# A change to a kernel

A Trainium2 kernel in raw Bass. Each change is traced through the code before it is run; then its result is given, and at the end why.

## The inputs

From the reference program:

~~~python
kernel_name = 'mk_xattn_ffn_d1_seqx_r8_a1cd44'
~~~

The reference program's inputs, by name, type and shape:

~~~text
x: float32 [8, 128, 128]
ctx_2048: float32 [8, 120, 256]
mask_BxS2_if0: int32 [8, 120]
L0_xattn_W_in: float32 [128, 128]
L0_xattn_b_in: float32 [128]
L0_xattn_g_res: float32 [128]
L0_xattn_g_init: float32 [256]
L0_ffn_Wr: float32 [8, 128]
L0_ffn_Wg: float32 [8, 512, 128]
L0_ffn_Wu: float32 [8, 512, 128]
L0_ffn_Wd: float32 [8, 128, 512]
~~~

## The kernel

This version passes the check below. Parts that the changes do not touch are left out, as marked.

~~~python
from contextlib import ExitStack
import numpy as np
import concourse.bass as bass
from concourse import mybir
ALU = mybir.AluOpType
ACT = mybir.ActivationFunctionType
F32 = mybir.dt.float32
F32R = mybir.dt.float32r
BF16 = mybir.dt.bfloat16
F16 = mybir.dt.float16
I32 = mybir.dt.int32
AX_X = mybir.AxisListType.X
P = 128
B = 8
S = 128
D = 128
CW = 256
PL = 120
E = 8
F = 512
FC = F // P
HALVES = 2
HB = B // HALVES
HT = HB * S
T = B * S
TOP = 2
KB = TOP * B
NT = (TOP * T + E * (P - 1)) // P
DIRECT = 2
LATE = 3
PARTS = 3
MORE = T // P - 1
RING = 4
LN_EPS = 1e-5
RMS_EPS = 1e-5
F32_EPS = float(np.finfo(np.float32).eps)
LOW = -3.0e38
WARM = (4, 9, 4)
A_WIN, A_GINIT, A_ROUTER, A_GRES, A_ALL = 0, 128, 256, 264, 265
C_DESC, C_STEP, C_TILE, C_COL, C_CODE, C_BASE, C_SKIP, C_ROW, C_ALL = 0, 8, 15, 38, 166, 182, 190, 198, 199
def build(nc, x_rows, ctx_rows, mask_t, params, decays, consts, bias, w_gate_up, w_down, out):
    with ExitStack() as stack:
        def sb(name, shape, dt=F32):
            return stack.enter_context(nc.sbuf_tensor(name, shape, dt))
        def psum(name):
            return stack.enter_context(nc.psum_tensor(name, [P, 512], F32))
        def sem(name):
            return stack.enter_context(nc.semaphore(name))
        tok_d = nc.dram_tensor("tok_d", [T, D], F32).ap()
        y_d = nc.dram_tensor("y_d", [TOP * T, D], F32).ap()
        ps_g = [psum(f"ps_g{i}") for i in range(2)]
        ps_u = [psum(f"ps_u{i}") for i in range(2)]
        ps_x = [psum(f"ps_x{i}") for i in range(2)]
        ps_out = [psum(f"ps_out{i}") for i in range(2)]
# ... lines 55 to 110 left out
        both = sb("both", [P, B, E], BF16)
# ... lines 112 to 141 left out
        tok = sb("tok", [P, NT, D])
        tok_t = sb("tok_t", [P, 3, P])
        relu_g = sb("relu_g", [P, 2, F])
        hid_t = sb("hid_t", [P, 2, F])
        y_sb = sb("y_sb", [P, NT, D])
        y_back = sb("y_back", [P, TOP, B, D])
        ctx_sq = y_back[:].rearrange("p k b d -> p (k b d)")
        y_first = x_h
        y_second = xr
        o_sb = x_sb
        zeros = sb("zeros", [P, 512])
        token_i = sb("token_i", [P, B, S], I32)
        token_id = sb("token_id", [P, B * S])
        no_slot = sb("no_slot", [P, LATE])
        late_id = sb("late_id", [P, LATE])
        slot_token = sb("slot_token", [P, LATE, B * S])
        late_weight = sb("late_weight", [P, KB, LATE])
        rest1 = sb("rest1", [P, KB, LATE])
        rest2 = sb("rest2", [P, KB, LATE])
        weight_part = sb("weight_part", [P, KB, PARTS, LATE], BF16)
        slot_weight = sb("slot_weight", [P, LATE])
        desc = con[:, C_DESC:C_DESC + E].rearrange("p (a e) -> p a e", a=1).to_broadcast([P, B, E])
        x_in = [sem(f"x_in{i}") for i in range(2)]
        ctx_half = [sem(f"ctx_half{i}") for i in range(2)]
        par_in = sem("par_in")
        decay_in = sem("decay_in")
        con_in = sem("con_in")
        mask_in = sem("mask_in")
        bias_in = sem("bias_in")
        down_in = sem("down_in")
        ring_in = [sem(f"ring_in{i}") for i in range(RING)]
# ... lines 173 to 175 left out
        first_done = sem("first_done")
        y_in = [sem(f"y_in{h}") for h in range(HALVES)]
        stored = sem("stored")
        dve_step = sem("dve_step")
        pool_step = sem("pool_step")
        ident_ready = sem("ident_ready")
# ... lines 182 to 229 left out
        expert_ready = sem("expert_ready")
        weight_ready = sem("weight_ready")
        tokt_ps = sem("tokt_ps")
        tokt_ready = sem("tokt_ready")
        g_done = sem("g_done")
        u_done = sem("u_done")
        relu_done = sem("relu_done")
        hid_done = sem("hid_done")
        y_done = sem("y_done")
        y_ready = sem("y_ready")
        token_ready = sem("token_ready")
        zero_ready = sem("zero_ready")
        y_zeroed = sem("y_zeroed")
        part_ready = sem("part_ready")
        slot_weight_ps = sem("slot_weight_ps")
        slot_weight_ready = sem("slot_weight_ready")
        slot_token_ready = sem("slot_token_ready")
        late_ps = sem("late_ps")
        second_ready = sem("second_ready")
        out_ready = sem("out_ready")
        def cols(h):
            return slice(h * HT, (h + 1) * HT)
        def seqs(h):
            return slice(h * HB, (h + 1) * HB)
        block = stack.enter_context(nc.Block())
        @block.sync
        def _(sp):
            cv = ctx_rows.rearrange("p (b c) -> p b c", b=B)
            xv = x_rows.rearrange("s (b d) -> s b d", b=B)
            sp.dma_start(mask_i[:], mask_t).then_inc(mask_in, 16)
            for h in range(HALVES):
                sp.dma_start(ctx_sb[:, seqs(h), :], cv[:, seqs(h), :]).then_inc(ctx_half[h], 16)
            for h in range(HALVES):
                sp.dma_start(x_sb[:, seqs(h), :], xv[:, seqs(h), :]).then_inc(x_in[h], 16)
            sp.dma_start(con[:], consts).then_inc(con_in, 16)
            sp.dma_start(patch[PL:PL + 1, :, :].rearrange("a b d -> a (b d)"), bias).then_inc(bias_in, 16)
            sp.wait_ge(pick_ready, 1)
            sp.dma_start(wd_all[:].rearrange("p e n -> p (e n)"), w_down).then_inc(down_in, 16)
            for j in range(RING):
                sp.dma_start(w_ring[:, j, :], w_gate_up[j, :, :]).then_inc(ring_in[j], 16)
            tv = tok_d.rearrange("(s b) d -> s b d", b=B)
            for h in range(HALVES):
                sp.wait_ge(xr_ready, h + 1)
                sp.dma_start(tv[:, seqs(h), :], xr[:, seqs(h), :]).then_inc(tok_stored, 16)
            for j in range(RING, E):
                sp.wait_ge(u_done, j - RING + 1)
                sp.dma_start(w_ring[:, j % RING, :], w_gate_up[j, :, :]).then_inc(ring_in[j % RING], 16)
            sp.wait_ge(zero_ready, 1)
            zv = y_d.rearrange("(c p r) d -> c p (r d)", c=4, p=P)
            for c in range(4):
                sp.dma_start(zv[c, :, :], zeros[:]).then_inc(y_zeroed, 16)
            sp.wait_ge(expert_ready, 1)
            for j in range(E, NT):
                e = sp.value_load(expert_of[j:j + 1, 0:1], min_val=0, max_val=E - 1)
                sp.wait_ge(u_done, j - RING + 1)
                sp.dma_start(w_ring[:, j % RING, :], w_gate_up[bass.ds(e, 1), :, :].rearrange("a p n -> p (a n)")
                             ).then_inc(ring_in[j % RING], 16)
            yv = y_d.rearrange("(k s b) d -> k s b d", k=TOP, b=B)
            sp.wait_ge(put_done, 16 * (NT - LATE))
            for h in range(HALVES):
                sp.dma_start(y_back[:, :, seqs(h), :].rearrange("p k b d -> p k (b d)"),
                             yv[:, :, seqs(h), :].rearrange("k s b d -> s k (b d)")).then_inc(y_in[h], 16)
            ov = out.rearrange("s (b d) -> s b d", b=B)
            for h in range(HALVES):
                sp.wait_ge(out_ready, h + 1)
                sp.dma_start(ov[:, seqs(h), :], o_sb[:, seqs(h), :]).then_inc(stored, 16)
            sp.wait_ge(stored, 16 * HALVES)
        @block.gpsimd
        def _(pool):
            steps = [0]
            def chain(ins):
                steps[0] += 1
                ins.then_inc(pool_step, 1)
                pool.wait_ge(pool_step, steps[0])
            nc.gpsimd.memset(half_neg[:], -0.5)
            nc.gpsimd.memset(no_row[:], 0)
            chain(nc.gpsimd.memset(ones[:], 1.0))
            nc.gpsimd.affine_select(out=tri[:], in_=ones[0:PL, 0:PL], compare_op=ALU.is_ge, fill=0.0, base=0,
                                    pattern=[[1, PL]], channel_multiplier=-1).then_inc(tri_ready, 1)
            nc.gpsimd.affine_select(out=ident[:], in_=ones[:], compare_op=ALU.is_equal, fill=0.0, base=0,
                                    pattern=[[-1, P]], channel_multiplier=1).then_inc(ident_ready, 1)
            nc.gpsimd.iota(t1_i[:], pattern=[[1, S]], base=1, channel_multiplier=0)
            nc.gpsimd.iota(p1_i[:], pattern=[[0, 1]], base=1, channel_multiplier=1).then_inc(iota_ready, 1)
            pool.wait_ge(zeros_ready, 2)
            nc.gpsimd.memset(seq_cols[:].rearrange("p b m -> p (b m)")[:, 0:B * B:B + 1], 1.0)
            nc.gpsimd.affine_select(out=seq_rows[:], in_=seq_rows[:], compare_op=ALU.not_equal, fill=1.0, base=0,
                                    pattern=[[-1, B], [0, PL]], channel_multiplier=1).then_inc(seq_ready, 1)
            pool.wait_ge(ident_ready, 1)
            nc.gpsimd.tensor_scalar(centre[:], ident[:], 1.0, -1.0 / D, ALU.mult, ALU.add)
            pool.wait_ge(par_in, 16)
            nc.gpsimd.tensor_tensor(w_in_g[:], par[:, A_WIN:A_WIN + D],
                                    par[:, A_GRES:A_GRES + 1].to_broadcast([P, D]), ALU.mult).then_inc(win_ready, 1)
            chain(nc.gpsimd.memset(ones_b[:], 1.0))
            nc.gpsimd.affine_select(out=tri_b[:], in_=ones_b[:], compare_op=ALU.is_ge, fill=0.0, base=0,
                                    pattern=[[1, P]], channel_multiplier=-1).then_inc(trib_ready, 1)
            def scale_patches(h):
                pool.wait_ge(ctx_half[h], 16)
                nc.gpsimd.tensor_tensor(patch[0:PL, seqs(h), :], ctx_sb[0:PL, seqs(h), 0:D],
                                        par[0:PL, A_GINIT:A_GINIT + D].rearrange("p (a d) -> p a d", a=1
                                                                                 ).to_broadcast([PL, HB, D]),
                                        ALU.mult).then_inc(patch_ready, 1)
            def patch_rms(h):
                pool.wait_ge(ss_ready, HB * (h + 1))
                chain(nc.gpsimd.tensor_scalar(ctx_ms[:, seqs(h)], ctx_ss[:, seqs(h)], 1.0 / CW, RMS_EPS,
                                              ALU.mult, ALU.add))
                nc.gpsimd.tensor_tensor(ctx_rms[:, seqs(h)], ctx_ms[:, seqs(h)], half_neg[0:PL, 0:HB], ALU.pow
                                        ).then_inc(rms_ready, 1)
            for h in range(HALVES):
                scale_patches(h)
                patch_rms(h)
            for h in range(HALVES):
                pool.wait_ge(var_ready, h + 1)
                nc.gpsimd.tensor_tensor(rstd[:, 0, seqs(h)], var_e[:, 0, seqs(h)], half_neg[:, 0:HB], ALU.pow
                                        ).then_inc(rstd_ready, 1)
            pool.wait_ge(var_ready, 2 * HALVES)
            nc.gpsimd.tensor_tensor(rstd[:, 1, :], var_e[:, 1, :], half_neg[:], ALU.pow).then_inc(rstd_ready, 1)
            pool.wait_ge(rstd_ready, HALVES + 1)
            nc.gpsimd.tensor_tensor(shift[:], mean_n[:], rstd[:, 1, :], ALU.mult).then_inc(shift_ready, 1)
            nc.gpsimd.iota(token_i[:], pattern=[[1, B], [B, S]], base=0, channel_multiplier=0).then_inc(token_ready, 1)
            nc.gpsimd.indirect_dma_start(
                out=tok[:, 0, :], out_offset=None, in_=x_rows.rearrange("s (b d) -> (s b) d", b=B),
                in_offset=bass.IndirectOffsetOnAxis(ap=no_row[:, 0:1], axis=0),
                bounds_check=T - 1, oob_is_err=False).then_inc(first_done, 16)
            pool.wait_ge(get_ready, 1)
            pool.wait_ge(tok_stored, 16 * HALVES)
            pool.wait_ge(first_done, 16)
            for j in range(DIRECT, NT):
                nc.gpsimd.indirect_dma_start(
                    out=tok[:, j, :], out_offset=None, in_=tok_d,
                    in_offset=bass.IndirectOffsetOnAxis(ap=get_at[:, j:j + 1], axis=0),
                    bounds_check=T - 1, oob_is_err=False).then_inc(tok_in[j], 16)
            pool.wait_ge(y_zeroed, 64)
            for j in range(NT - LATE):
                pool.wait_ge(y_ready, j + 1)
                nc.gpsimd.indirect_dma_start(
                    out=y_d, out_offset=bass.IndirectOffsetOnAxis(ap=put_at[:, j:j + 1], axis=0),
                    in_=y_sb[:, j, :], in_offset=None,
                    bounds_check=TOP * T - 1, oob_is_err=False).then_inc(put_done, 16)
        @block.scalar
        def _(act):
            act.dma_start(par[:], params).then_inc(par_in, 16)
            act.dma_start(decay[:], decays).then_inc(decay_in, 16)
            def squares(h):
                act.wait_ge(ctx_half[h], 16)
                for b in range(h * HB, (h + 1) * HB):
                    nc.scalar.activation(ctx_sq[0:PL, b * CW:(b + 1) * CW], ctx_sb[0:PL, b, :], ACT.Square, accum_out=ctx_ss[:, b:b + 1]
                                         ).then_inc(ss_ready, 1)
            act.wait_ge(winc_ps, 1)
            nc.scalar.activation(w_in_c[:], ps_out[1][:, 0:D], ACT.Copy).then_inc(winc_ready, 1)
            act.wait_ge(rtc_ps, 1)
            nc.scalar.activation(w_rt_c[:], ps_out[0][:, 0:E], ACT.Copy).then_inc(rtc_ready, 1)
            def copy_xt(h):
                act.wait_ge(xt_ps, h + 1)
                nc.scalar.activation(x_t[:, cols(h)], ps_x[h][:], ACT.Copy).then_inc(xt_ready, 1)
            act.wait_ge(decay_in, 16)
            nc.scalar.activation(decay_hi[:], decay[0:PL, 0:PL], ACT.Copy).then_inc(decay_ready, 1)
            squares(0)
            squares(1)
            copy_xt(0)
            def scale_mix(h):
                act.wait_ge(rms_ready, h + 1)
                act.wait_ge(mix_ps, h + 1)
                for j in range(HB):
                    b = h * HB + j
                    last = nc.scalar.activation(mix[0:PL, b, :], ps_u[h][0:PL, j * S:(j + 1) * S], ACT.Copy,
                                                scale=ctx_rms[:, b:b + 1])
                last.then_inc(mix_ready, 1)
            scale_mix(0)
            copy_xt(1)
            scale_mix(1)
            for h in range(HALVES):
                act.wait_ge(x1t_ps, h + 1)
                nc.scalar.activation(x1_t[:, cols(h)], ps_g[h][:], ACT.Copy).then_inc(x1t_ready, 1)
            act.wait_ge(shift_ready, 1)
            for h in range(HALVES):
                for b in range(h * HB, (h + 1) * HB):
                    last = nc.scalar.activation(xr[:, b, :], x1[:, b, :], ACT.Identity, bias=shift[:, b:b + 1],
                                                scale=rstd[:, 1, b:b + 1])
                last.then_inc(xr_ready, 1)
            def relu(j):
                act.wait_ge(g_done, j + 1)
                if j >= 2:
                    act.wait_ge(hid_done, j - 1)
                nc.scalar.activation(relu_g[:, j % 2, :], ps_g[j % 2][:], ACT.Relu).then_inc(relu_done, 1)
            act.wait_ge(first_ready, 1)
            for b in range(B):
                last = nc.scalar.activation(rank_off[:, b, :], t1[:], ACT.Square, bias=first_rank[:, b, 1:2], scale=-1.0)
            last.then_inc(off_ready, 1)
            act.wait_ge(off_ready, 1)
            nc.scalar.activation(pick_slot[:, 1], rank_off[:], ACT.Relu, bias=1.0, scale=-1.0
                                 ).then_inc(slot_ready[1], 1)
            relu(0)
            act.wait_ge(lgm_ready, 1)
            for b in range(B):
                nc.scalar.activation(ex[:, b, :], lgm[:, b, :], ACT.Exp, scale=rstd[:, 1, b:b + 1],
                                     accum_out=z_all[:, b:b + 1]).then_inc(ex_ready, 1)
            def copy_y(j):
                act.wait_ge(y_done, j + 1)
                if j < NT - LATE:
                    nc.scalar.activation(y_sb[:, j, :], ps_out[1][:, 0:D], ACT.Copy).then_inc(y_ready, 1)
                else:
                    at = j - (NT - LATE)
                    act.wait_ge(slot_weight_ready, 1)
                    nc.scalar.activation(y_sb[:, j, :], ps_out[1][:, 0:D], ACT.Copy, scale=slot_weight[:, at:at + 1]
                                         ).then_inc(y_ready, 1)
            for j in range(NT):
                if j + 1 < NT:
                    relu(j + 1)
                copy_y(j)
            act.wait_ge(weight_ready, 1)
            for h in range(HALVES):
                act.wait_ge(y_in[h], 16)
                for b in range(h * HB, (h + 1) * HB):
                    last = nc.scalar.activation(y_second[:, b, :], y_back[:, 1, b, :], ACT.Copy,
                                                scale=weight[:, 1, b:b + 1])
                last.then_inc(second_ready, 1)
        @block.vector
        def _(dve):
            steps = [0]
            def step(ins):
                steps[0] += 1
                ins.then_inc(dve_step, 1)
                return steps[0]
            def chain(ins):
                dve.wait_ge(dve_step, step(ins))
            def row_stats(src, stage, h):
                for j in range(h * HB, (h + 1) * HB):
                    last = nc.vector.bn_stats(stats[:, stage, j, :], src[:, j, :])
                return step(last)
            def moments(stage, h, stats_at):
                dve.wait_ge(dve_step, stats_at)
                for j in range(h * HB, (h + 1) * HB):
                    last = nc.vector.bn_aggr(mv[:, stage, j, :], stats[:, stage, j, :])
                chain(last)
                scale, offset = (1.0 + RMS_EPS, RMS_EPS * LN_EPS) if stage == 0 else (1.0, LN_EPS)
                if stage == 1:
                    nc.vector.tensor_scalar(mean_n[:, seqs(h)], mv[:, stage, seqs(h), 0], -1.0, None, ALU.mult)
                nc.vector.tensor_scalar(var_e[:, stage, seqs(h)], mv[:, stage, seqs(h), 1], scale, offset,
                                        ALU.mult, ALU.add).then_inc(var_ready, 1)
            nc.vector.memset(seq_cols[:], 0.0).then_inc(zeros_ready, 1)
            nc.vector.memset(seq_rows[:], 0.0).then_inc(zeros_ready, 1)
# ... lines 471 to 473 left out
            nc.vector.tensor_copy(t1[:], t1_i[:])
            step(nc.vector.tensor_copy(p1[:], p1_i[:]))
            dve.wait_ge(mask_in, 16)
            nc.vector.tensor_copy(mask_f[:], mask_i[:]).then_inc(maskf_ready, 1)
            dve.wait_ge(csum_ready, 1)
            chain(nc.vector.tensor_scalar(wrap[:], ps_u[0][0:PL, 0:B], 0.5, float(S), ALU.is_lt, ALU.mult))
            chain(nc.vector.tensor_tensor(bpos[:], ps_u[0][0:PL, 0:B], wrap[:], ALU.add))
            for h in range(HALVES):
                nc.vector.tensor_tensor(hit[:, seqs(h), :],
                                        t1[0:PL, :].rearrange("p (a t) -> p a t", a=1).to_broadcast([PL, HB, S]),
                                        bpos[:, seqs(h)].rearrange("p (b a) -> p b a", a=1).to_broadcast([PL, HB, S]),
                                        ALU.is_equal).then_inc(hit_ready, 1)
            dve.wait_ge(count_ready, 1)
# ... lines 487 to 499 left out
            def add_projection(h):
                dve.wait_ge(rstd_ready, h + 1)
                dve.wait_ge(proj_ps, h + 1)
                for j in range(HB):
                    b = h * HB + j
                    last = nc.vector.scalar_tensor_tensor(x_h[:, b, :], ps_g[h][:, j * D:(j + 1) * D],
                                                          rstd[:, 0, b:b + 1], x_sb[:, b, :], ALU.mult, ALU.add)
                last.then_inc(xh_ready, 1)
            def add_depooled(h):
                dve.wait_ge(depool_ps, h + 1)
                dve.wait_ge(xh_ready, h + 1)
                nc.vector.tensor_tensor(x1[:, seqs(h), :], x_h[:, seqs(h), :],
                                        ps_x[h][:].rearrange("p (b d) -> p b d", b=HB), ALU.add
                                        ).then_inc(x1_ready, 1)
                dve.wait_ge(x1_ready, h + 1)
# ... lines 515 to 524 left out
            def wide(v):
                return v.rearrange("p (b a) -> p b a", a=1).to_broadcast([P, B, E])
            logits = ps_x[1][:, 0:B * E].rearrange("p (b e) -> p b e", b=B)
            dve.wait_ge(logits_ps, 1)
            chain(nc.vector.reduce_max(top[:, 0, :], logits, AX_X))
            nc.vector.tensor_tensor(lgm[:], logits, wide(top[:, 0, :]), ALU.subtract).then_inc(lgm_ready, 1)
            dve.wait_ge(lgm_ready, 1)
            chain(nc.vector.scalar_tensor_tensor(tie[:, 0], lgm[:], 0.0, desc, ALU.is_equal, ALU.mult))
# ... lines 533 to 539 left out
            chain(nc.vector.tensor_tensor(sel[:, 1], desc, wide(tie_m[:, 1, :]), ALU.is_equal))
            nc.vector.tensor_tensor(both[:], sel[:, 0], sel[:, 1], ALU.add).then_inc(both_ready, 1)
            def copy_tokt(j):
                dve.wait_ge(tokt_ps, j + 1)
                if j >= 3:
                    dve.wait_ge(u_done, j - 2)
                src = ps_x[1][:, j * P:(j + 1) * P] if j < DIRECT else ps_out[0][:, 0:P]
                nc.vector.tensor_copy(tok_t[:, j % 3, :], src).then_inc(tokt_ready, 1)
# ... lines 548 to 556 left out
            def match_rank(e):
                nc.vector.tensor_tensor(
                    pick_slot[:, e], t1[:].rearrange("p (a t) -> p a t", a=1).to_broadcast([P, B, P]),
                    first_rank[:, :, e:e + 1].to_broadcast([P, B, P]), ALU.is_equal).then_inc(slot_ready[e], 1)
# ... lines 561 to 572 left out
            behind_at = step(nc.vector.scalar_tensor_tensor(
                behind[:], rank, float(P), skip[:].rearrange("p (a e) -> p a e", a=1).to_broadcast([P, B, E]),
                ALU.is_gt, ALU.mult))
            dve.wait_ge(dve_step, behind_at)
            at = step(nc.vector.tensor_tensor(place[:], base_rank[:], behind[:], ALU.add))
            dve.wait_ge(dve_step, at)
            at = step(nc.vector.tensor_tensor(
                place_k[:].rearrange("p k b e -> p k (b e)"), sel[:].rearrange("p k b e -> p k (b e)"),
                place[:].rearrange("p (a b) e -> p a (b e)", a=1).to_broadcast([P, TOP, B * E]), ALU.mult))
            dve.wait_ge(dve_step, past_at)
            with nc.allow_low_precision(reason="whole numbers below 2**4, summed in float32"):
                nc.vector.reduce_sum(expert_of[:], past[:], AX_X).then_inc(expert_ready, 1)
            dve.wait_ge(dve_step, at)
            with nc.allow_low_precision(reason="whole numbers below 2**12, summed in float32"):
                chain(nc.vector.reduce_sum(slot[:], place_k[:].rearrange("p k b e -> p (k b) e"), AX_X))
            nc.vector.tensor_scalar(slot_row[:], slot[:], P - 1, None, ALU.bitwise_and)
            at = step(nc.vector.tensor_scalar(slot_tile[:], slot[:], 7, None, ALU.arith_shift_right))
            copy_tokt(0)
            dve.wait_ge(dve_step, at)
            chain(nc.vector.tensor_tensor(
                in_tile[:], con[:, C_TILE:C_TILE + NT].rearrange("p (a j) -> p a j", a=1).to_broadcast([P, KB, NT]),
# ... lines 594 to 605 left out
            dve.wait_ge(code_ps, 1)
            chain(nc.vector.tensor_scalar(put_at[:], ps_x[0][:, 0:NT], float(TOP * T), None, ALU.add))
            nc.vector.tensor_scalar(get_at[:], put_at[:], T - 1, None, ALU.bitwise_and).then_inc(get_ready, 1)
            def hidden(j):
                dve.wait_ge(relu_done, j + 1)
                dve.wait_ge(u_done, j + 1)
                if j >= 2:
                    dve.wait_ge(y_done, j - 1)
                nc.vector.tensor_tensor(hid_t[:, j % 2, :], relu_g[:, j % 2, :], ps_u[j % 2][:], ALU.mult
                                        ).then_inc(hid_done, 1)
            def weigh_choices():
                dve.wait_ge(ex_ready, B)
                chain(nc.vector.tensor_tensor(ex_at2[:], ex[:], sel[:, 1], ALU.mult))
                chain(nc.vector.reduce_sum(ex2[:], ex_at2[:], AX_X))
                chain(nc.vector.tensor_scalar(den1[:], z_all[:], F32_EPS, 1.0, ALU.mult, ALU.add))
                chain(nc.vector.tensor_tensor(den[:], den1[:], ex2[:], ALU.add))
                chain(nc.vector.reciprocal(weight[:, 0, :], den[:]))
                nc.vector.tensor_tensor(weight[:, 1, :], ex2[:], weight[:, 0, :], ALU.mult).then_inc(weight_ready, 1)
            def split_weights():
                late = slice(NT - LATE, NT)
                dve.wait_ge(weight_ready, 1)
                chain(nc.vector.tensor_tensor(
                    late_weight[:], in_tile[:, :, late],
                    weight[:].rearrange("p k (b a) -> p (k b) a", a=1).to_broadcast([P, KB, LATE]), ALU.mult))
                chain(nc.vector.tensor_copy(weight_part[:, :, 0, :], late_weight[:]))
                chain(nc.vector.tensor_tensor(rest1[:], late_weight[:], weight_part[:, :, 0, :], ALU.subtract))
                chain(nc.vector.tensor_copy(weight_part[:, :, 1, :], rest1[:]))
                chain(nc.vector.tensor_tensor(rest2[:], rest1[:], weight_part[:, :, 1, :], ALU.subtract))
                nc.vector.tensor_copy(weight_part[:, :, 2, :], rest2[:]).then_inc(part_ready, 1)
            def late_slots():
                late = slice(NT - LATE, NT)
                dve.wait_ge(token_ready, 1)
                at = step(nc.vector.tensor_copy(token_id[:], token_i[:].rearrange("p b s -> p (b s)")))
                chain(nc.vector.tensor_scalar(no_slot[:], put_at[:, late], float(TOP * T), float(T), ALU.is_ge, ALU.mult))
                chain(nc.vector.tensor_tensor(late_id[:], no_slot[:], get_at[:, late], ALU.add))
                dve.wait_ge(dve_step, at)
            def match_tokens(at):
                nc.vector.tensor_scalar(slot_token[:, at, :], token_id[:], late_id[:, at:at + 1], None, ALU.is_equal
                                        ).then_inc(slot_token_ready, 1)
            def sum_parts():
                dve.wait_ge(slot_weight_ps, 1)
                nc.vector.reduce_sum(slot_weight[:], ps_x[0][:, 0:PARTS * LATE].rearrange("p (c j) -> p j c", c=PARTS),
                                     AX_X).then_inc(slot_weight_ready, 1)
            hidden(0)
            for e in range(2, DIRECT):
                match_rank(e)
            for j in range(NT):
                if j + 2 == DIRECT:
                    hidden(j + 1)
                if j + 2 < NT:
                    copy_tokt(j + 2)
                if j + 2 != DIRECT and j + 1 < NT:
                    hidden(j + 1)
                if j == 3:
                    weigh_choices()
                if j == 4:
                    split_weights()
                if j == 5:
                    late_slots()
                if j == 7:
                    sum_parts()
                if 8 <= j < 8 + LATE:
                    match_tokens(j - 8)
            for h in range(HALVES):
                dve.wait_ge(y_in[h], 16)
                for b in range(h * HB, (h + 1) * HB):
                    last = nc.vector.scalar_tensor_tensor(y_first[:, b, :], y_back[:, 0, b, :], weight[:, 0, b:b + 1],
                                                          x1[:, b, :], ALU.mult, ALU.add)
            chain(last)
            for h in range(HALVES):
                dve.wait_ge(second_ready, h + 1)
                at = step(nc.vector.tensor_tensor(y_back[:, 0, seqs(h), :], y_first[:, seqs(h), :],
                                                  y_second[:, seqs(h), :], ALU.add))
            dve.wait_ge(dve_step, at)
            for h in range(HALVES):
                dve.wait_ge(late_ps, h + 1)
                nc.vector.tensor_tensor(o_sb[:, seqs(h), :], y_back[:, 0, seqs(h), :],
                                        ps_x[h][:].rearrange("p (b d) -> p b d", b=HB), ALU.add).then_inc(out_ready, 1)
        @block.tensor
        def _(pe):
            def transpose_half(src, dst, h, done):
                for j in range(HB):
                    last = nc.tensor.transpose(dst[:, j * S:(j + 1) * S], src[:, h * HB + j, :], ident[:])
                last.then_inc(done, 1)
            pe.wait_ge(tri_ready, 1)
            pe.wait_ge(maskf_ready, 1)
            nc.tensor.matmul(ps_u[0][0:PL, 0:B], tri[:], mask_f[:], start=True, stop=True).then_inc(csum_ready, 1)
            pe.wait_ge(par_in, 16)
            pe.wait_ge(win_ready, 1)
            nc.tensor.matmul(ps_out[1][:, 0:D], centre[:], w_in_g[:], start=True, stop=True).then_inc(winc_ps, 1)
            nc.tensor.matmul(ps_out[0][:, 0:E], centre[:], par[:, A_ROUTER:A_ROUTER + E], start=True, stop=True
                             ).then_inc(rtc_ps, 1)
            pe.wait_ge(seq_ready, 1)
            for b in range(B):
                pe.wait_ge(hit_ready, b // HB + 1)
                last = nc.tensor.matmul(ps_u[1][0:B, 0:S], seq_cols[:, b, :], hit[:, b, :],
                                        start=(b == 0), stop=(b == B - 1))
            last.then_inc(count_ready, 1)
            def turn_x(h):
                pe.wait_ge(x_in[h], 16)
                transpose_half(x_sb, ps_x[h], h, xt_ps)
            def mix_decays(h):
                pe.wait_ge(decay_ready, 2)
                pe.wait_ge(pick_ready, h + 1)
                nc.tensor.matmul(ps_u[h][0:PL, :], decay_hi[:], pick[:, cols(h)], start=True, stop=False)
                nc.tensor.matmul(ps_u[h][0:PL, :], decay_lo[:], pick[:, cols(h)], start=False, stop=True
                                 ).then_inc(mix_ps, 1)
            def project(h):
                pe.wait_ge(xt_ready, h + 1)
                for j in range(HB):
                    b = h * HB + j
                    last = nc.tensor.matmul(ps_g[h][:, j * D:(j + 1) * D], x_t[:, b * S:(b + 1) * S], w_in_c[:],
                                            start=True, stop=True)
                last.then_inc(proj_ps, 1)
            pe.wait_ge(winc_ready, 1)
# ... lines 721 to 741 left out
            def keep_clock(n):
                for _ in range(n):
                    nc.tensor.matmul(ps_u[1][0:PL, :], hit[:, 0, 0:PL], hit[:, 0:HB, :], start=True, stop=True)
# ... lines 745 to 768 left out
            def number_slots():
                pe.wait_ge(code_ready, 1)
                for q in range(KB):
                    pe.wait_ge(row_ready, q // B + 1)
                    last = nc.tensor.matmul(ps_x[0][:, 0:NT], in_row[:, q, :], code_tile[:, q, :], start=(q == 0),
                                            stop=(q == KB - 1))
                last.then_inc(code_ps, 1)
            def next_tokens(j):
                if j >= 1:
                    pe.wait_ge(tokt_ready, j)
                if j < DIRECT:
                    pe.wait_ge(slot_ready[j], 1)
                    for b in range(B):
                        last = nc.tensor.matmul(ps_x[1][:, j * P:(j + 1) * P], xr[:, b, :], pick_slot[:, j, b, :],
                                                start=(b == 0), stop=(b == B - 1))
                else:
                    pe.wait_ge(tok_in[j], 16)
                    last = nc.tensor.transpose(ps_out[0][:, 0:P], tok[:, j, :], ident[:])
                last.then_inc(tokt_ps, 1)
            def expert_at(j):
                return pe.value_load(expert_of[j:j + 1, 0:1], min_val=0, max_val=E - 1)
            def gate_up(j):
# ... lines 791 to 794 left out
                for c in range(FC):
                    last = nc.tensor.matmul(ps_g[j % 2][:, c * P:(c + 1) * P],
                                            w_ring[:, j % RING, c * P:(c + 1) * P], tok_t[:, j % 3, :],
                                            start=True, stop=True)
                last.then_inc(g_done, 1)
                if j >= 2:
                    pe.wait_ge(hid_done, j - 1)
                for c in range(FC):
                    last = nc.tensor.matmul(ps_u[j % 2][:, c * P:(c + 1) * P],
                                            w_ring[:, j % RING, F + c * P:F + (c + 1) * P], tok_t[:, j % 3, :],
                                            start=True, stop=True)
                last.then_inc(u_done, 1)
            def down(j):
                if j == E:
                    pe.wait_ge(expert_ready, 1)
                e = j if j < E else expert_at(j)
                wd = wd_all[:, bass.ds(e, 1), :].rearrange("p a n -> p (a n)")
                pe.wait_ge(hid_done, j + 1)
                if j >= 1:
                    pe.wait_ge(y_ready, j)
                for c in range(FC):
                    last = nc.tensor.matmul(ps_out[1][:, 0:D], hid_t[:, j % 2, c * P:(c + 1) * P],
                                            wd[:, c * D:(c + 1) * D], start=(c == 0), stop=(c == FC - 1))
                last.then_inc(y_done, 1)
            pe.wait_ge(xr_ready, HALVES)
            next_tokens(0)
            gate_up(0)
            next_tokens(1)
            number_slots()
            pe.wait_ge(down_in, 16)
            def weigh_slots():
                pe.wait_ge(part_ready, 1)
                for q in range(KB):
                    last = nc.tensor.matmul(ps_x[0][:, 0:PARTS * LATE], in_row[:, q, :],
                                            weight_part[:, q, :, :].rearrange("p c j -> p (c j)"),
                                            start=(q == 0), stop=(q == KB - 1))
                last.then_inc(slot_weight_ps, 1)
            def add_late(at):
                j = NT - LATE + at
                pe.wait_ge(slot_token_ready, at + 1)
                pe.wait_ge(y_ready, j + 1)
                for h in range(HALVES):
                    for i in range(HB):
                        b = h * HB + i
                        last = nc.tensor.matmul(ps_x[h][:, i * D:(i + 1) * D], slot_token[:, at, b * S:(b + 1) * S],
                                                y_sb[:, j, :], start=(at == 0 and i == 0), stop=(at == LATE - 1),
                                                skip_group_check=True)
                    if at == LATE - 1:
                        last.then_inc(late_ps, 1)
            for j in range(NT):
                if j + 1 < NT:
                    gate_up(j + 1)
                if j == 6:
                    weigh_slots()
                if j == NT - 1:
                    add_late(0)
                if j + 2 == DIRECT:
                    down(j)
                    down(j + 1)
                if j + 2 < NT:
                    next_tokens(j + 2)
                if not DIRECT - 2 <= j < DIRECT:
                    down(j)
            add_late(1)
            add_late(2)
    return nc
def constants():
# ... lines 862 to 877 left out
def kernel(x, ctx_2048, mask_BxS2_if0, L0_xattn_W_in, L0_xattn_b_in, L0_xattn_g_res, L0_xattn_g_init,
# ... lines 879 to 894 left out
    arrays = {
# ... lines 896 to 901 left out
        "bias": np.tile(np.asarray(L0_xattn_b_in).reshape(1, D), (1, B)),
# ... lines 903 to 907 left out
    args = [nc.dram_tensor(k, v.shape, mybir.dt.from_np(v.dtype), kind="ExternalInput").ap()
            for k, v in arrays.items()]
    out = nc.dram_tensor("out", (S, B * D), F32, kind="ExternalOutput").ap()
# ... lines 911 to 914 left out
~~~

## The check

Each version is built for the chip and then run in the instruction-level simulator with its race detector on. The run must end, and the outputs must be finite and agree with the reference within bounds. A version can fail by a data race, a semaphore race, a deadlock, NaN or inf, wrong values, a read of memory that it has not written, or a refusal by the build. The simulator fills memory that was never written with NaN and refuses most reads of bytes that still belong to an earlier tile.

## Change 1, to the kernel above

~~~diff
--- before.py
+++ after.py
@@ -154,7 +154,9 @@
         token_id = sb("token_id", [P, B * S])
         no_slot = sb("no_slot", [P, LATE])
         late_id = sb("late_id", [P, LATE])
-        slot_token = sb("slot_token", [P, LATE, B * S])
+        slot_token = sb("slot_token", [P, LATE, B * S], BF16)
+        y_part = sb("y_part", [P, LATE, PARTS, D], BF16)
+        y_rest = sb("y_rest", [P, LATE, D])
         late_weight = sb("late_weight", [P, KB, LATE])
         rest1 = sb("rest1", [P, KB, LATE])
         rest2 = sb("rest2", [P, KB, LATE])
@@ -245,6 +247,12 @@
         slot_weight_ready = sem("slot_weight_ready")
         slot_token_ready = sem("slot_token_ready")
         late_ps = sem("late_ps")
+        top_ready = sem("top_ready")
+        rest_ready = sem("rest_ready")
+        mid_ready = sem("mid_ready")
+        low_ready = sem("low_ready")
+        first_half = sem("first_half")
+        sum_ready = sem("sum_ready")
         second_ready = sem("second_ready")
         out_ready = sem("out_ready")
         def cols(h):
@@ -290,10 +298,10 @@
                 sp.dma_start(y_back[:, :, seqs(h), :].rearrange("p k b d -> p k (b d)"),
                              yv[:, :, seqs(h), :].rearrange("k s b d -> s k (b d)")).then_inc(y_in[h], 16)
             ov = out.rearrange("s (b d) -> s b d", b=B)
-            for h in range(HALVES):
-                sp.wait_ge(out_ready, h + 1)
-                sp.dma_start(ov[:, seqs(h), :], o_sb[:, seqs(h), :]).then_inc(stored, 16)
-            sp.wait_ge(stored, 16 * HALVES)
+            for i in range(0, 4, 2):
+                sp.wait_ge(out_ready, i + 1)
+                sp.dma_start(ov[:, 2 * i:2 * i + 2, :], o_sb[:, 2 * i:2 * i + 2, :]).then_inc(stored, 16)
+            sp.wait_ge(stored, 64)
         @block.gpsimd
         def _(pool):
             steps = [0]
@@ -365,6 +373,17 @@
                     out=y_d, out_offset=bass.IndirectOffsetOnAxis(ap=put_at[:, j:j + 1], axis=0),
                     in_=y_sb[:, j, :], in_offset=None,
                     bounds_check=TOP * T - 1, oob_is_err=False).then_inc(put_done, 16)
+            def low_part(at):
+                pool.wait_ge(mid_ready, at + 1)
+                nc.gpsimd.tensor_tensor(y_part[:, at, 2, :], y_rest[:, at, :], y_part[:, at, 1, :], ALU.subtract
+                                        ).then_inc(low_ready, 1)
+            for at in range(LATE - 1):
+                low_part(at)
+            pool.wait_ge(first_half, 1)
+            pool.wait_ge(second_ready, 1)
+            nc.gpsimd.tensor_tensor(y_back[:, 0, seqs(0), :], y_first[:, seqs(0), :], y_second[:, seqs(0), :], ALU.add
+                                    ).then_inc(sum_ready, 1)
+            low_part(LATE - 1)
         @block.scalar
         def _(act):
             act.dma_start(par[:], params).then_inc(par_in, 16)
@@ -430,19 +449,27 @@
                 else:
                     at = j - (NT - LATE)
                     act.wait_ge(slot_weight_ready, 1)
-                    nc.scalar.activation(y_sb[:, j, :], ps_out[1][:, 0:D], ACT.Copy, scale=slot_weight[:, at:at + 1]
-                                         ).then_inc(y_ready, 1)
-            for j in range(NT):
-                if j + 1 < NT:
-                    relu(j + 1)
-                copy_y(j)
-            act.wait_ge(weight_ready, 1)
-            for h in range(HALVES):
+                    nc.scalar.activation(y_part[:, at, 0, :], ps_out[1][:, 0:D], ACT.Copy,
+                                         scale=slot_weight[:, at:at + 1]).then_inc(top_ready, 1)
+                    act.wait_ge(rest_ready, at + 1)
+                    nc.scalar.activation(y_part[:, at, 1, :], y_rest[:, at, :], ACT.Copy).then_inc(mid_ready, 1)
+            def weigh_second(h):
+                act.wait_ge(weight_ready, 1)
                 act.wait_ge(y_in[h], 16)
                 for b in range(h * HB, (h + 1) * HB):
                     last = nc.scalar.activation(y_second[:, b, :], y_back[:, 1, b, :], ACT.Copy,
                                                 scale=weight[:, 1, b:b + 1])
                 last.then_inc(second_ready, 1)
+            for j in range(NT - 1):
+                relu(j + 1)
+                copy_y(j)
+            weigh_second(0)
+            copy_y(NT - 1)
+            weigh_second(1)
+            ov = out.rearrange("s (b d) -> s b d", b=B)
+            for i in range(1, 4, 2):
+                act.wait_ge(out_ready, i + 1)
+                act.dma_start(ov[:, 2 * i:2 * i + 2, :], o_sb[:, 2 * i:2 * i + 2, :]).then_inc(stored, 16)
         @block.vector
         def _(dve):
             steps = [0]
@@ -642,6 +669,12 @@
             def match_tokens(at):
                 nc.vector.tensor_scalar(slot_token[:, at, :], token_id[:], late_id[:, at:at + 1], None, ALU.is_equal
                                         ).then_inc(slot_token_ready, 1)
+            def take_top(at):
+                dve.wait_ge(top_ready, at + 1)
+                dve.wait_ge(slot_weight_ready, 1)
+                nc.vector.scalar_tensor_tensor(y_rest[:, at, :], ps_out[1][:, 0:D], slot_weight[:, at:at + 1],
+                                               y_part[:, at, 0, :], ALU.mult, ALU.subtract
+                                               ).then_inc(rest_ready, 1)
             def sum_parts():
                 dve.wait_ge(slot_weight_ps, 1)
                 nc.vector.reduce_sum(slot_weight[:], ps_x[0][:, 0:PARTS * LATE].rearrange("p (c j) -> p j c", c=PARTS),
@@ -666,21 +699,30 @@
                     sum_parts()
                 if 8 <= j < 8 + LATE:
                     match_tokens(j - 8)
-            for h in range(HALVES):
+                if NT - LATE <= j < NT - 1:
+                    take_top(j - (NT - LATE))
+            def weigh_first(h):
                 dve.wait_ge(y_in[h], 16)
                 for b in range(h * HB, (h + 1) * HB):
                     last = nc.vector.scalar_tensor_tensor(y_first[:, b, :], y_back[:, 0, b, :], weight[:, 0, b:b + 1],
                                                           x1[:, b, :], ALU.mult, ALU.add)
-            chain(last)
-            for h in range(HALVES):
-                dve.wait_ge(second_ready, h + 1)
-                at = step(nc.vector.tensor_tensor(y_back[:, 0, seqs(h), :], y_first[:, seqs(h), :],
-                                                  y_second[:, seqs(h), :], ALU.add))
-            dve.wait_ge(dve_step, at)
-            for h in range(HALVES):
-                dve.wait_ge(late_ps, h + 1)
-                nc.vector.tensor_tensor(o_sb[:, seqs(h), :], y_back[:, 0, seqs(h), :],
-                                        ps_x[h][:].rearrange("p (b d) -> p b d", b=HB), ALU.add).then_inc(out_ready, 1)
+                last.then_inc(first_half, 1)
+            def add_late(i):
+                dve.wait_ge(sum_ready, i // 2 + 1)
+                dve.wait_ge(late_ps, i + 1)
+                nc.vector.tensor_tensor(o_sb[:, 2 * i:2 * i + 2, :], y_back[:, 0, 2 * i:2 * i + 2, :],
+                                        ps_x[i // 2][:, (i % 2) * 2 * D:(i % 2 + 1) * 2 * D].rearrange(
+                                            "p (b d) -> p b d", b=2), ALU.add).then_inc(out_ready, 1)
+            weigh_first(0)
+            take_top(LATE - 1)
+            weigh_first(1)
+            dve.wait_ge(first_half, 2)
+            dve.wait_ge(second_ready, 2)
+            dve.wait_ge(sum_ready, 1)
+            nc.vector.tensor_tensor(y_back[:, 0, seqs(1), :], y_first[:, seqs(1), :], y_second[:, seqs(1), :], ALU.add
+                                    ).then_inc(sum_ready, 1)
+            for i in range(4):
+                add_late(i)
         @block.tensor
         def _(pe):
             def transpose_half(src, dst, h, done):
@@ -810,8 +852,10 @@
                 e = j if j < E else expert_at(j)
                 wd = wd_all[:, bass.ds(e, 1), :].rearrange("p a n -> p (a n)")
                 pe.wait_ge(hid_done, j + 1)
-                if j >= 1:
+                if 1 <= j <= NT - LATE:
                     pe.wait_ge(y_ready, j)
+                elif j > NT - LATE:
+                    pe.wait_ge(rest_ready, j - (NT - LATE))
                 for c in range(FC):
                     last = nc.tensor.matmul(ps_out[1][:, 0:D], hid_t[:, j % 2, c * P:(c + 1) * P],
                                             wd[:, c * D:(c + 1) * D], start=(c == 0), stop=(c == FC - 1))
@@ -830,16 +874,15 @@
                                             start=(q == 0), stop=(q == KB - 1))
                 last.then_inc(slot_weight_ps, 1)
             def add_late(at):
-                j = NT - LATE + at
                 pe.wait_ge(slot_token_ready, at + 1)
-                pe.wait_ge(y_ready, j + 1)
-                for h in range(HALVES):
-                    for i in range(HB):
-                        b = h * HB + i
-                        last = nc.tensor.matmul(ps_x[h][:, i * D:(i + 1) * D], slot_token[:, at, b * S:(b + 1) * S],
-                                                y_sb[:, j, :], start=(at == 0 and i == 0), stop=(at == LATE - 1),
-                                                skip_group_check=True)
-                    if at == LATE - 1:
+                pe.wait_ge(low_ready, at + 1)
+                for b in range(B):
+                    for c in range(PARTS):
+                        last = nc.tensor.matmul(ps_x[b // HB][:, (b % HB) * D:(b % HB + 1) * D],
+                                                slot_token[:, at, b * S:(b + 1) * S], y_part[:, at, c, :],
+                                                start=(at == 0 and b % HB == 0 and c == 0),
+                                                stop=(at == LATE - 1 and c == PARTS - 1), skip_group_check=True)
+                    if at == LATE - 1 and b % 2 == 1:
                         last.then_inc(late_ps, 1)
             for j in range(NT):
                 if j + 1 < NT:
~~~

### Trace

1. The diff, in order.
   - `slot_token` becomes BF16; `y_part` [P,3,3,128] BF16 and `y_rest` [P,3,128] F32 are new.
   - Six semaphores are added: `top_ready`, `rest_ready`, `mid_ready`, `low_ready`, `first_half`, `sum_ready`.
   - SP stores pieces i=0,2 of `o_sb` and waits `stored` 64.
   - Pool gains `low_part` and the half 0 sum into `y_back`.
   - ACT writes `y_part` parts 0 and 1, moves `weigh_second(0)` before the last `copy_y`, and stores pieces 1,3.
   - DVE gains `take_top`, `weigh_first`, the half 1 sum and a four-piece `add_late` reading `ps_x[i // 2]`.
   - PE `down` waits `rest_ready` for tiles 21 and 22; `add_late` runs 24 matmuls per tile and, for the last tile, increments `late_ps` after b=1,3,5,7.

2. Sizes. NT = (2048 + 1016) // 128 = 23, so NT-LATE = 20. `slot_token` falls from 12288 to 6144 bytes per partition. `y_part` adds 2304 and `y_rest` 1536. The net is a reduction, so space closes.

3. Operands. The late matmuls take BF16 for both operands and write F32 PSUM, 128 columns inside one bank. `take_top` has one PSUM input, `ps_out[1]`, and writes SBUF. `low_part` and the Pool sum touch SBUF only. The 0/1 match is exact in BF16. Three BF16 parts of an F32 value carry about 24 bits, so the values hold up.

4. Can the late chain deadlock? At j=20 PE runs `gate_up(21)`, `next_tokens(22)`, then `down(20)`, which waits `hid_done` 21 and `y_ready` 20. ACT has made exactly 20 `y_ready` increments, for tiles 0 to 19. ACT `copy_y(20)` writes part 0 and gives `top_ready` 1. DVE, after `hidden(21)`, runs `take_top(0)` and gives `rest_ready` 1. ACT writes part 1 and gives `mid_ready` 1. Pool, after issuing 20 puts, writes part 2 and gives `low_ready` 1.

5. At j=21, `down(21)` waits `rest_ready` 1. ACT runs `relu(22)` before `copy_y(21)`, so DVE's `hidden(22)` is not held by `take_top(1)`. At j=22 PE runs `add_late(0)` on `low_ready` 1, then `down(22)` on `rest_ready` 2, which `take_top(1)` in the DVE loop supplies. No cycle has appeared so far.

6. The tail. SP waits `put_done` 320, the 20 puts Pool issued before any `low_part`, then loads both halves. ACT runs `weigh_second(0)` on `y_in[0]`, then `copy_y(22)`. DVE runs `weigh_first(0)`, then `take_top(2)` on `top_ready` 3. Pool sums half 0 on `first_half` 1 and `second_ready` 1, then `low_part(2)` on `mid_ready` 3. None of these waits for a later item of its own chain, so the tail advances.

7. Is `ps_out[1]` safe between ACT, DVE and PE? `take_top` waits `top_ready` `at + 1`, after ACT's read. `down(21)` and `down(22)` wait `rest_ready` 1 and 2, after DVE's read. For `down(20)` the wait is `y_ready` 20. All three engines are ordered on this bank.

8. SBUF parts. Pool reads `y_rest` after `mid_ready`, which ACT raises only after `rest_ready`; the DVE write is behind it. PE reads parts 0, 1 and 2 after `low_ready`, behind the same chain. Tiles 20 to 22 of `y_sb` are no longer written, and the puts read only j below 20; PE no longer reads `y_sb`.

9. `y_back`. Pool writes half 0 after DVE has read it (`first_half` 1). The incoming DMA of half 1 touches other bytes. DVE writes half 1 after `first_half` 2, `second_ready` 2 and `sum_ready` 1. That last wait fixes the order of the two `sum_ready` increments from Pool and DVE, so values 1 and 2 each have a single meaning.

10. Stores. `out_ready` counts 1 to 4 in DVE order. SP waits 1 and 3, ACT waits 2 and 4, and pieces cover b 0:2, 4:6 and 2:4, 6:8. `stored` gathers four times 16 and is only waited on at the full 64, so the mixed queues are harmless there.

11. Accumulation flags. In `ps_x[0]`, start is true only at at=0, b=0, c=0; in `ps_x[1]` only at at=0, b=4, c=0. The Trainium skill's PSUM page says the first matmul clears the bits of the whole bank, and later groups on disjoint columns overwrite where the bit is clear. The other column ranges therefore start correctly and later tiles add. The earlier `ps_x[0]` reader, `sum_parts`, precedes `rest_ready` 1 on DVE and so precedes `low_ready` 1.

12. The piecewise handover of `ps_x`. PE in `add_late(2)` runs b=0 (c=0..2), b=1 (c=0..2), then increments:
    `if at == LATE - 1 and b % 2 == 1: last.then_inc(late_ps, 1)`.
    At that moment `late_ps` is 1, and PE goes on at once with b=2 and b=3, writing `ps_x[0]` columns 256:512. Six matmuls into that bank remain, with no wait between them.

13. DVE's side is `dve.wait_ge(late_ps, i + 1)` and then a read of `ps_x[i // 2][:, (i % 2) * 2 * D:...]`. For i=0 it waits 1 and reads `ps_x[0]` columns 0:256. The bytes differ from those PE is writing, but `ps_g/ps_u/ps_x/ps_out` are each [P,512] F32, that is, one 2 KiB bank per tensor. The bank and all four quadrants are the same.

14. Does another DVE wait order that read behind b=3? Before it stand `first_half` 2, `second_ready` 2 and `sum_ready` 1. Those come from DVE, ACT and Pool work; none follows a PE matmul of `add_late(2)`. Pool's half 0 sum even precedes `low_part(2)`, which releases those matmuls. Only `late_ps` 2 would put b=3 behind, and i=0 asks for 1. The same holds for i=2: it waits 3 and reads `ps_x[1]` columns 0:256 while PE may write b=6,7 into columns 256:512 of that bank.

15. The Trainium skill's PSUM page states that a TensorE write and a VectorE read of one bank and quadrant at once raise `PSUM_COLLISION` even on disjoint columns, and that guards belong on the bank. Before the change, `late_ps` 1 came only after the last matmul into `ps_x[0]`, so the remaining writes were in the other bank. That protection is gone.

16. Would timing hide it? After `mid_ready` 3, PE needs `low_part(2)` and 24 short matmuls. DVE needs `weigh_first(1)`, ACT's `weigh_second(1)` and a 512-column add. The two paths are of similar length, so overlap is plausible but not certain. An ordering-based detector needs no overlap at all.

17. Weighing. Deadlock, semaphore counts, values, space and the SBUF chains close. The one open place is DVE's read for i=0 or i=2 beside PE's remaining writes in the same bank, a PSUM bank conflict with no ordering. The forecast is a data race of that kind, tempered by the chance that late DVE work keeps the accesses apart in time and the detector judges bytes only.

Verdict before the run: it fails with a data race (chance of passing: 24 in 100).

### Result

The version failed with a data race.

~~~text
PsumBankConflict: PSUM bank conflict (core 0): DVE READ(ps_x0) and the earlier PE WRITE(ps_x0) both use PSUM bank 4, partitions 0-31, and nothing orders them: the earlier instruction is PE instruction #501 and engine DVE is only synchronized with PE instructions through #495.
Prior Instruction I-2351 :  PE Matmult out=[dt.float32@ps_x0_set+384:[[512, 128], [1, 128]]] in=[dt.bfloat16@y_part_set+1024:[[1152, 128], [1, 128]], dt.bfloat16@slot_token_set+2432:[[3072, 128], [1, 128]]] start_tensor_calc=False stop_tensor_calc=True tile_size=(128, 128) tile_position=(0, 0)  update:S[late_ps]++1
Current Instruction I-1104 : DVE TensorTensor wait:S[late_ps]>=1 out=[dt.float32@x_sb_set:[[1024, 128], [1, 256]]] in=[dt.float32@y_back_set:[[2048, 128], [1, 256]], dt.float32@ps_x0_set:[[512, 128], [1, 256]]] op=AluOpType.add  update:S[out_ready]++1
~~~

## Trying a fix

Steps 12 to 14 found it. The DVE read behind `S[late_ps]>=1` is ordered through PE #495, which ends b=1; #501 ends b=3, six matmuls later in `ps_x0`. The wait must cover the whole bank: 2 for i=0, 4 for i=2.

~~~diff
--- before.py
+++ after.py
@@ -710,5 +710,5 @@
             def add_late(i):
                 dve.wait_ge(sum_ready, i // 2 + 1)
-                dve.wait_ge(late_ps, i + 1)
+                dve.wait_ge(late_ps, 2 * (i // 2) + 2)
                 nc.vector.tensor_tensor(o_sb[:, 2 * i:2 * i + 2, :], y_back[:, 0, 2 * i:2 * i + 2, :],
                                         ps_x[i // 2][:, (i % 2) * 2 * D:(i % 2 + 1) * 2 * D].rearrange(
~~~

The wait becomes 2, 2, 4, 4. PE raises `late_ps` to 2 after its last write to `ps_x[0]` and to 4 after its last to `ps_x[1]`, so each DVE read follows every write to its bank. PE supplies exactly 4 increments and waits for nothing DVE does after these waits, so no deadlock appears. The four adds and stores remain. The remaining risk is a second fault in the tail that the first one hid; the printed chains there look closed. Chance of passing: 88 in 100.

The patched version passed the check.

The run confirms that the single new wait clears the check; the patched version was not run on a chip. It cures the fault: every read of `ps_x` by DVE's `add_late` now follows PE's last write to its bank. The wait for i=2 mends `ps_x[1]` too, a pair that the message did not name and no run tested alone. Given up is the overlap of DVE's first add on each bank with PE's last six matmuls there.

## Why change 1 failed

Ordering between two engines in PSUM goes by bank and quadrant, not by byte; the rule is on the Trainium skill's PSUM page. Before the change, each `late_ps` increment followed the last matmul into its bank, and that protected DVE's read.

On a chip. The skill page measures a TensorE write against a VectorE read of one bank and quadrant, even at disjoint columns, as `PSUM_COLLISION` (status 1004), with mostly wrong data for the colliding reader. That harm needs the two to overlap in time; this kernel was not run on a chip.

The trace in hindsight. The forecast was right, and steps 12 to 15 decided it. The result confirms the i=0 pair and settles the doubt in step 17 that the detector "judges bytes only": it reported disjoint columns. Step 16 rested on a guess about path lengths, which no run measured. The conflict at i=2, which step 14 also found, follows from the same lines but was not named by the message. The pass of the patched version supports the closures in steps 4 to 11 within the simulator. The trace named no second kind of fault, and none showed after the patch.

To carry over. When a PSUM result is handed over in pieces so that the reader can start earlier, check at each semaphore value whether the writer still has matmuls to issue into the same bank and quadrant, even at other columns.
